# A change to a kernel

A Trainium2 kernel in raw Bass. Each change is traced through the code before it is run; then its result is given, and at the end why.

## The inputs

From the reference program:

~~~python
kernel_name = 'mk_dlrm_tower_d1_rec_r8_6da897'
~~~

The reference program's inputs, by name, type and shape:

~~~text
dense_ctx: float32 [2048, 16]
ids: int32 [2048, 39]
tbl_0: float32 [125000, 16]
tbl_1: float32 [125000, 16]
tbl_2: float32 [1250, 16]
tbl_3: float32 [125000, 16]
tbl_4: float32 [1000, 16]
tbl_5: float32 [1250, 16]
tbl_6: float32 [12500, 16]
tbl_7: float32 [1000, 16]
tbl_8: float32 [1000, 16]
tbl_9: float32 [125000, 16]
tbl_10: float32 [1250, 16]
tbl_11: float32 [1250, 16]
tbl_12: float32 [12500, 16]
tbl_13: float32 [1000, 16]
tbl_14: float32 [12500, 16]
tbl_15: float32 [1000, 16]
tbl_16: float32 [125000, 16]
tbl_17: float32 [125000, 16]
tbl_18: float32 [12500, 16]
tbl_19: float32 [12500, 16]
tbl_20: float32 [125000, 16]
tbl_21: float32 [1000, 16]
tbl_22: float32 [12500, 16]
tbl_23: float32 [12500, 16]
tbl_24: float32 [125000, 16]
tbl_25: float32 [12500, 16]
tbl_26: float32 [12500, 16]
tbl_27: float32 [12500, 16]
tbl_28: float32 [1250, 16]
tbl_29: float32 [12500, 16]
tbl_30: float32 [1000, 16]
tbl_31: float32 [1250, 16]
tbl_32: float32 [12500, 16]
tbl_33: float32 [1250, 16]
tbl_34: float32 [1000, 16]
tbl_35: float32 [12500, 16]
tbl_36: float32 [1000, 16]
tbl_37: float32 [1000, 16]
tbl_38: float32 [125000, 16]
W_top1: float32 [272, 512]
b_top1: float32 [512]
W_top2: float32 [512, 256]
b_top2: float32 [256]
W_top3: float32 [256, 1]
L0_rec_w0: float32 [39, 39, 128]
L0_rec_w1: float32 [39, 64, 128]
L0_rec_w2: float32 [39, 64, 128]
L0_rec_b0: float32 [128]
L0_rec_b1: float32 [128]
L0_rec_b2: float32 [128]
~~~

## The kernel

This version passes the check below. Lines that stand in the diff are not repeated here, as marked.

~~~python
from contextlib import ExitStack
import concourse.bass as bass
from concourse import mybir
P = 128
B = 2048
F = 39
D = 16
S = 128
HALF = S // 2
BT = B // P
LANES = 4
Q = D // LANES
CHUNK = LANES * P
CHUNKS = BT * Q
PARTS = 3
ROT = 3
ROWS0 = ROT * F
ROTATIONS = list(range(1, (F + 1) // 2)) + [0]
T0 = -(-len(ROTATIONS) // ROT)
T1 = (F + 1) // 2
# ... lines 21 to 28 stand in the diff
M1 = H1 // P
M2 = H2 // P
NB = 512
VOCAB = [125000, 125000, 1250, 125000, 1000, 1250, 12500, 1000, 1000, 125000, 1250, 1250, 12500, 1000, 12500,
         1000, 125000, 125000, 12500, 12500, 125000, 1000, 12500, 12500, 125000, 12500, 12500, 12500, 1250,
         12500, 1000, 1250, 12500, 1250, 1000, 12500, 1000, 1000, 125000]
ALU = mybir.AluOpType
ACT = mybir.ActivationFunctionType
# ... lines 37 to 47 stand in the diff
        def ps(name, shape, dt=F32):
# ... lines 49 to 108 stand in the diff
        s_h1r = sem("s_h1r")
        s_h2 = sem("s_h2")
        s_h2r = sem("s_h2r")
# ... lines 112 to 187 stand in the diff
                    pool.tensor_tensor(lanesum[:, :, :], r[:, :, 0:half], r[:, :, half:], ALU.add) \
                        .then_inc(s_add, 1)
                    pool.wait_ge(s_add, done + 1)
                else:
                    pool.tensor_tensor(lanesum[:, :, :], lanesum[:, :, :], r[:, :, 0:half], ALU.add) \
                        .then_inc(s_add, 1)
                    pool.wait_ge(s_add, done + 1)
                    pool.tensor_tensor(lanesum[:, :, :], lanesum[:, :, :], r[:, :, half:], ALU.add) \
                        .then_inc(s_add, 1)
                    pool.wait_ge(s_add, done + 2)
                pool.sem_inc(s_sum, 1)
# ... lines 199 to 273 stand in the diff
                act.wait_ge(s_xt, n + 1)
                wait_past(act, s_sel, I0 * n)
                nc.scalar.activation(x0parts[:, :], ps_xt[0:PARTS * F, :], ACT.Copy).then_inc(s_x0, 1)
            def stack_copy(n, made):
# ... lines 278 to 310 stand in the diff
            for q in range(Q):
                step(0, q)
# ... lines 313 to 327 stand in the diff
                    if m == 0:
                        wait_past(act, s_y, n)
                    nc.scalar.activation(hidden[:, M1 + m, :], z[:, :], ACT.Relu,
                                         bias=bt2_sb[:, m:m + 1]).then_inc(s_h2r, 1)
                act.wait_ge(s_y, n + 1)
                nc.scalar.activation(y_sb[0:1, bass.ds(NB * n, NB)], ps_z2[0:1, :], ACT.Copy).then_inc(s_yc, 1)
            mlp(0)
            with act.Fori(1, B // NB) as n:
                mlp(n)
        @block.tensor
        def _(pe):
            def transposes(n, q):
                wait_past(pe, s_x0, n)
                for d in range(LANES):
# ... lines 342 to 419 stand in the diff
                    for k in range(M1):
                        pe.wait_ge(s_h1r, M1 * n + k + 1)
                        last = nc.tensor.matmul(z[:, :], wt2_sb[:, k, P * m:P * (m + 1)], hidden[:, k, :],
                                                start=k == 0, stop=k == M1 - 1)
                    last.then_inc(s_h2, 1)
                wait_past(pe, s_yc, n)
                for k in range(M2):
                    pe.wait_ge(s_h2r, M2 * n + k + 1)
                    last = nc.tensor.matmul(ps_z2[0:1, :], wt3_sb[:, k:k + 1], hidden[:, M1 + k, :],
                                            start=k == 0, stop=k == M2 - 1)
                last.then_inc(s_y, 1)
            mlp(0)
            with pe.Fori(1, B // NB) as n:
                mlp(n)
def kernel(**inputs):
    import ml_dtypes
    import numpy as np
    import concourse.bacc as bacc
    from concourse.bass_utils import run_bass_kernel_spmd as run
    f32 = np.float32
    x = {k: np.asarray(v) for k, v in inputs.items()}
    w0 = x["L0_rec_w0"]
    w0a, w0b = np.zeros((P, T0, S), f32), np.zeros((P, T0, S), f32)
    sel = np.zeros((PARTS * F, 2 * I0, P), ml_dtypes.bfloat16)
    h = np.arange(F)
    rows = [part * F for part in range(PARTS)]
    for i in range(ROT):
        for r0 in rows:
            sel[r0 + h, 0, i * F + h] = 1
    for n, r in enumerate(ROTATIONS):
        t, i = divmod(n, ROT)
        k = (h + r) % F
        w0a[i * F + h, t] = w0[h, k]
        if r:
            w0b[i * F + h, t] = w0[k, h]
        for r0 in rows:
            sel[r0 + k, 1 + t, i * F + h] = 1
    def pairs(w):
        full = np.zeros((2 * T1, HALF, S), f32)
        full[:F] = w
        return np.ascontiguousarray(full.reshape(T1, P, S).transpose(1, 0, 2))
    swap = np.r_[HALF:S, 0:HALF]
    cin_bias = np.stack([x["L0_rec_b0"], x["L0_rec_b1"][swap], x["L0_rec_b2"]], axis=1)
    wt1 = x["W_top1"][np.r_[swap, S:S + S + DENSE]]
    arrays = {
        "ids": np.ascontiguousarray(x["ids"].reshape(BT, P, F)),
        "dense_t": np.ascontiguousarray(x["dense_ctx"].T),
        "sel": sel,
        "ident": np.eye(P, dtype=ml_dtypes.bfloat16),
        "w0a": w0a,
        "w0b": w0b,
        "w1": pairs(x["L0_rec_w1"][:, :, swap]),
        "w2": pairs(x["L0_rec_w2"]),
        "cin_bias": np.ascontiguousarray(cin_bias),
        "wt1": np.ascontiguousarray(wt1),
        "bt1": np.ascontiguousarray(x["b_top1"].reshape(M1, P).T),
        "wt2": x["W_top2"],
        "bt2": np.ascontiguousarray(x["b_top2"].reshape(M2, P).T),
        "wt3": np.ascontiguousarray(x["W_top3"].reshape(M2, P).T),
    }
    tables = {f"tbl_{f}": x[f"tbl_{f}"] for f in range(F)}
    nc = bacc.Bacc("TRN2", target_bir_lowering=False, num_devices=1)
    def dram(name, a):
        return nc.dram_tensor(name, a.shape, mybir.dt.from_np(a.dtype), kind="ExternalInput").ap()
    tbl_aps = [dram(f"tbl_{f}", tables[f"tbl_{f}"]) for f in range(F)]
    aps = {name: dram(name, a) for name, a in arrays.items()}
    out = nc.dram_tensor("out", (B, 1), F32, kind="ExternalOutput").ap()
    x0rows = nc.dram_tensor("x0rows", (2, 2 * T1, CHUNK), F32, kind="Internal").ap()
    dlrm_tower(nc, tbl_aps, x0rows=x0rows, out=out, **aps)
    arrays.update(tables)
    r = run(nc, [arrays], core_ids=[0])
    return r.results[0]["out"]
~~~

## The check

Each version is built for the chip and then run in the instruction-level simulator with its race detector on. The run must end, and the outputs must be finite and agree with the reference within bounds. A version can fail by a data race, a semaphore race, a deadlock, NaN or inf, wrong values, a read of memory that it has not written, or a refusal by the build. The simulator fills memory that was never written with NaN and refuses most reads of bytes that still belong to an earlier tile.

## Change 1, to the kernel above

~~~diff
--- before.py
+++ after.py
@@ -21,8 +21,12 @@
 I0 = (T0 + 1) // 2
 I1 = T1 // 2
 TWICE = 4
-ITEMS = I0 + 2 * I1
-RING = 6
+PRODS = 6
+SPLITS = 6
+SPLIT_PLACE = 7
+SELECT_PLACE = 5
+STACK_PLACE = 9
+LAG = 3
 H1 = 512
 H2 = 256
 DENSE = 16
@@ -37,11 +41,31 @@
 F32 = mybir.dt.float32
 BF16 = mybir.dt.bfloat16
 I32 = mybir.dt.int32
-assert I0 % 2 == 0 and I1 % 2 == 0 and ITEMS % RING == 0 and Q % 2 == 0
+F32R = mybir.dt.float32r
+WHOLE, V, G = "whole", "V", "G"
+KINDS1 = [G, V, G, V, G, V, G, V, G]
+KINDS2 = [G, V, G, G, V, G, G, V, G]
+LAYER1 = [(1, j, kind) for j, kind in enumerate([WHOLE] + KINDS1)]
+LAYER0 = [(0, j, WHOLE) for j in range(I0)]
+LAYER2 = [(2, j, kind) for j, kind in enumerate([WHOLE] + KINDS2)]
+ITEMS = LAYER1 + LAYER0 + LAYER2
+LAST_ITEMS = LAYER1 + LAYER2
+def count(items, kinds):
+    return sum(kind in kinds for _, _, kind in items)
+NI = len(ITEMS)
+NS = count(ITEMS, (V, G))
+NV = count(ITEMS, (V,))
+NG = count(ITEMS, (G,))
+SPLIT_AT = [k for k, (_, _, kind) in enumerate(ITEMS) if kind != WHOLE]
+SW = 2 * (I1 - 1)
+assert I0 % 2 == 0 and Q % 2 == 0 and NI % PRODS == 0 and NS % SPLITS == 0
 def wait_past(eng, sem, value):
     if not isinstance(value, int) or value > 0:
         eng.wait_ge(sem, value)
-def dlrm_tower(nc, tables, ids, dense_t, sel, ident, w0a, w0b, w1, w2, cin_bias, wt1, bt1, wt2, bt2, wt3, x0rows, out):
+def first_item(c):
+    return I0 + NI * c
+def dlrm_tower(nc, tables, ids, dense_t, sel, ident, w0a, w0b, w1, w2, cin_bias, wt1, bt1, wt2, bt2, wt3,
+               x0rows, out):
     with ExitStack() as ctx:
         def sb(name, shape, dt=F32):
             return ctx.enter_context(nc.sbuf_tensor(name, shape, dt))
@@ -49,60 +73,75 @@
             return ctx.enter_context(nc.psum_tensor(name, shape, dt))
         def sem(name):
             return ctx.enter_context(nc.semaphore(name))
-        sel_sb = sb("sel_sb", [PARTS * F, 2 * I0, P], BF16)
+        sel_buf = sb("sel_buf", [P, I0 * P])
         ident_sb = sb("ident_sb", [P, P], BF16)
-        w0a_sb = sb("w0a_sb", [P, T0, S])
-        w0b_sb = sb("w0b_sb", [P, T0, S])
         w0_sb = sb("w0_sb", [P, T0, S])
-        w1_sb = sb("w1_sb", [P, T1, S])
-        w2_sb = sb("w2_sb", [P, T1, S])
+        w1_sb = sb("w1_sb", [P, 2, S])
+        w2_sb = sb("w2_sb", [P, 2, S])
+        w_hi = sb("w_hi", [P, 2, SW, S], F32R)
+        w_lo = sb("w_lo", [P, 2, SW, S], F32R)
         cb_sb = sb("cb_sb", [P, 3])
-        wt1_sb = sb("wt1_sb", [P, 2, H1])
-        wt1d_sb = sb("wt1d_sb", [DENSE, H1])
-        dense_sb = sb("dense_sb", [DENSE, B])
-        wt2_sb = sb("wt2_sb", [P, M1, H2])
         wt3_sb = sb("wt3_sb", [P, M2])
         bt1_sb = sb("bt1_sb", [P, M1])
         bt2_sb = sb("bt2_sb", [P, M2])
         ids_sb = sb("ids_sb", [P, F], I32)
         emb = sb("emb", [P, F, D])
-        rem = sb("rem", [P, F, D])
-        rem2 = sb("rem2", [P, F, D])
         parts = sb("parts", [P, D, PARTS * F], BF16)
         x0parts = sb("x0parts", [PARTS * F, CHUNK], BF16)
         x0stack = sb("x0stack", [P, CHUNK])
-        x0rep = sb("x0rep", [P, I1 + TWICE, 2, CHUNK])
-        hidden = x0rep[:, 0:I1, :, :].rearrange("p a b n -> p (a b) n")
-        maps1 = sb("maps1", [P, CHUNK])
-        maps2 = sb("maps2", [P, CHUNK])
-        prod = sb("prod", [P, RING, 2, CHUNK])
+        x0rep = sb("x0rep", [P, TWICE + I1, 2, CHUNK])
+        prod = sb("prod", [P, PRODS, 2, CHUNK])
+        hi = sb("hi", [P, SPLITS, 2, CHUNK], F32R)
+        lo = sb("lo", [P, SPLITS, 2, CHUNK], F32R)
         direct = sb("direct", [P, 2, 2, CHUNK])
         lanesum = sb("lanesum", [P, 2, CHUNK // 2])
         logit = sb("logit", [P, 2, B])
-        y_sb = sb("y_sb", [1, B])
-        ps_sel = ps("ps_sel", [P, 2, 2, CHUNK])
+        ps_sel = ps("ps_sel", [P, 2, CHUNK])
+        maps1 = ps("maps1", [P, CHUNK])
+        maps2 = ps("maps2", [P, CHUNK])
         ps_z0 = ps("ps_z0", [P, CHUNK])
         ps_z1 = ps("ps_z1", [P, CHUNK])
         ps_z2 = ps("ps_z2", [P, CHUNK])
         ps_xt = ps("ps_xt", [P, CHUNK], BF16)
+        sel_sb = sel_buf[0:PARTS * F, :].bitcast(BF16).rearrange("p (g m) -> p g m", m=P)
+        stage0 = prod[:, 0:2, :, :].rearrange("p a b n -> p (a b n)")[:, 0:2 * T0 * S] \
+            .rearrange("p (a g m) -> p a g m", a=2, m=S)
+        stage = x0rep[:, 0:5, :, :].rearrange("p a b n -> p (a b n)")[:, 0:2 * SW * S] \
+            .rearrange("p (a g m) -> p a g m", a=2, m=S)
+        once = x0rep[:, TWICE:2 * TWICE, :, :].rearrange("p a b n -> p (a b n)")
+        dense_sb = once[0:DENSE, 0:B]
+        wt1_sb = once[:, B:B + 2 * H1].rearrange("p (k m) -> p k m", k=2)
+        wt2_sb = once[:, B + 2 * H1:B + 2 * H1 + M1 * H2].rearrange("p (k m) -> p k m", k=M1)
+        wt1d_sb = sel_buf[0:DENSE, 0:H1]
+        hidden = x0rep[:, 2 * TWICE:, :, :].rearrange("p a b n -> p (a b) n")
+        y_sb = direct[0:1, :, :, :].rearrange("p a b n -> p (a b n)")
+        ps_h1 = (ps_sel[:, 0, :], ps_sel[:, 1, :], maps1[:, :], maps2[:, :])
+        s_ids = sem("s_ids")
         s_cin_w = sem("s_cin_w")
+        s_mlp_c = sem("s_mlp_c")
         s_mlp_w = sem("s_mlp_w")
-        s_ids = sem("s_ids")
+        s_store = sem("s_store")
+        s_rep = [sem(f"s_rep{j}") for j in range(I1)]
         s_gather = sem("s_gather")
         s_w0 = sem("s_w0")
+        s_whi = sem("s_whi")
+        s_wlo = sem("s_wlo")
         s_step = sem("s_step")
         s_split = sem("s_split")
         s_xt = sem("s_xt")
         s_x0 = sem("s_x0")
         s_sel = sem("s_sel")
         s_stack = sem("s_stack")
-        s_store = sem("s_store")
-        s_rep = [sem(f"s_rep{j}") for j in range(I1)]
         s_prod = sem("s_prod")
+        s_hi = sem("s_hi")
+        s_lov = sem("s_lov")
+        s_log = sem("s_log")
         s_used = sem("s_used")
-        s_relu0 = sem("s_relu0")
-        s_relu1 = sem("s_relu1")
-        s_relu2 = sem("s_relu2")
+        s_maps1 = sem("s_maps1")
+        s_maps2 = sem("s_maps2")
+        s_direct0 = sem("s_direct0")
+        s_direct1 = sem("s_direct1")
+        s_direct2 = sem("s_direct2")
         s_add = sem("s_add")
         s_sum = sem("s_sum")
         s_h1 = sem("s_h1")
@@ -112,76 +151,102 @@
         s_y = sem("s_y")
         s_yc = sem("s_yc")
         s_out = sem("s_out")
-        CIN_LOADS = 7
-        MLP_LOADS = 7
+        CIN_LOADS = 9
         ADDS = 2 * Q
         block = ctx.enter_context(nc.Block())
-        def base(c):
-            return I0 + ITEMS * c
         def pair(parity, j):
-            return x0rep[:, I1 + j if parity and j < TWICE else j, :, :]
+            return x0rep[:, j if parity and j < TWICE else TWICE + j, :, :]
+        def wait_lo(eng, kind, c, items, k):
+            if kind == V:
+                eng.wait_ge(s_lov, NV * c + count(items[:k + 1], (V,)))
+            else:
+                eng.wait_ge(s_log, NG * c + count(items[:k + 1], (G,)))
+        def wait_split_free(eng, c, items, k):
+            before = count(items[:k], (V, G)) - SPLITS
+            if before >= 0:
+                at = [i for i, (_, _, kind) in enumerate(items) if kind != WHOLE][before]
+                eng.wait_ge(s_used, first_item(c) + at + 1)
+            elif not isinstance(c, int) or c > 0:
+                eng.wait_ge(s_used, first_item(c - 1) + SPLIT_AT[before + NS] + 1)
+        def split_slot(items, k):
+            return count(items[:k], (V, G)) % SPLITS
+        def make_lo(eng, op, c, items, k, done):
+            slot = split_slot(items, k)
+            eng.wait_ge(s_hi, NS * c + count(items[:k + 1], (V, G)))
+            wait_split_free(eng, c, items, k)
+            op(lo[:, slot, :, :], prod[:, (I0 + k) % PRODS, :, :], hi[:, slot, :, :].bitcast(F32),
+               ALU.subtract).then_inc(done, 1)
         @block.sync
         def _(sp):
             def replicate(n, parity):
                 sp.wait_ge(s_stack, n + 1)
                 sp.nop(nofuse=True)
                 if not isinstance(n, int) or n > 1:
-                    sp.wait_ge(s_prod, base(n - 1))
+                    sp.wait_ge(s_prod, first_item(n - 1))
                     sp.nop(nofuse=True)
                 sp.dma_start(x0rows[parity], x0stack[0:2 * T1, :]).then_inc(s_store, 16)
                 sp.wait_ge(s_store, 16 * (n + 1))
                 sp.nop(nofuse=True)
                 for j in range(I1):
                     if not isinstance(n, int) or n > 0:
-                        sp.wait_ge(s_prod, base(n - 1) + j + 1 + (0 if j < TWICE else I1 + I0))
+                        sp.wait_ge(s_prod, first_item(n - 1) + j + 1 + (0 if j < TWICE else I1 + I0))
                         sp.nop(nofuse=True)
                     for i in range(2):
                         rows = x0rows[parity, 4 * j + i:4 * j + i + 3:2, :]
                         sp.dma_start(pair(parity, j)[HALF * i:HALF * (i + 1), :, :],
                                      rows[None, :, :].broadcast_to([HALF, 2, CHUNK])).then_inc(s_rep[j], 16)
-            def next_ids(t):
-                sp.wait_ge(s_gather, 16 * F * (t + 1))
+            def load_ids(t):
+                sp.wait_ge(s_gather, 16 * F * t)
                 sp.nop(nofuse=True)
-                sp.dma_start(ids_sb[:, :], ids[bass.ds(t + 1, 1), :, :].rearrange("o p f -> (o p) f")) \
+                sp.dma_start(ids_sb[:, :], ids[bass.ds(t, 1), :, :].rearrange("o p f -> (o p) f")) \
                     .then_inc(s_ids, 16)
+            def step(t, q):
+                replicate(Q * t + q + 1, (q + 1) % 2)
             sp.dma_start(ids_sb[:, :], ids[0]).then_inc(s_ids, 16)
-            for dst, src in ((sel_sb[:, :, :], sel), (ident_sb[:, :], ident), (w0a_sb[:, :, :], w0a),
-                             (w0b_sb[:, :, :], w0b), (w1_sb[:, :, :], w1), (w2_sb[:, :, :], w2),
-                             (cb_sb[:, :], cin_bias)):
+            for dst, src in ((stage[:, 0, :, :], w1[:, 2:, :]), (stage[:, 1, :, :], w2[:, 2:, :]),
+                             (stage0[:, 0, :, :], w0a), (stage0[:, 1, :, :], w0b),
+                             (sel_sb, sel), (ident_sb[:, :], ident), (w1_sb[:, :, :], w1[:, 0:2, :]),
+                             (w2_sb[:, :, :], w2[:, 0:2, :]), (cb_sb[:, :], cin_bias)):
                 sp.dma_start(dst, src).then_inc(s_cin_w, 16)
-            for dst, src in ((wt1_sb[:, :, :], wt1[0:2 * P, :].rearrange("(k p) m -> p k m", p=P)),
-                             (wt1d_sb[:, :], wt1[2 * P:, :]), (dense_sb[:, :], dense_t),
-                             (wt2_sb[:, :, :], wt2.rearrange("(k p) m -> p k m", p=P)),
-                             (wt3_sb[:, :], wt3), (bt1_sb[:, :], bt1), (bt2_sb[:, :], bt2)):
-                sp.dma_start(dst, src).then_inc(s_mlp_w, 16)
+            for dst, src in ((wt3_sb[:, :], wt3), (bt1_sb[:, :], bt1), (bt2_sb[:, :], bt2)):
+                sp.dma_start(dst, src).then_inc(s_mlp_c, 16)
+            load_ids(1)
+            sp.wait_ge(s_wlo, 2)
             replicate(0, 0)
-            next_ids(0)
-            for q in range(Q):
-                replicate(q + 1, (q + 1) % 2)
-            with sp.Fori(1, BT - 1) as t:
-                next_ids(t)
-                for q in range(Q):
-                    replicate(Q * t + q + 1, (q + 1) % 2)
+            step(0, 0)
+            step(0, 1)
+            with sp.Fori(0, BT - 2) as t:
+                load_ids(t + 2)
+                for q in range(2, Q):
+                    step(t, q)
+                for q in range(2):
+                    step(t + 1, q)
+            for q in range(2, Q):
+                step(BT - 2, q)
             for q in range(Q - 1):
-                replicate(Q * (BT - 1) + q + 1, (q + 1) % 2)
+                step(BT - 1, q)
+            sp.wait_ge(s_prod, first_item(CHUNKS - 1))
+            sp.dma_start(dense_sb, dense_t).then_inc(s_mlp_w, 16)
+            sp.dma_start(wt1_sb, wt1[0:2 * P, :].rearrange("(k p) m -> p k m", p=P)).then_inc(s_mlp_w, 16)
+            sp.dma_start(wt2_sb, wt2.rearrange("(k p) m -> p k m", p=P)).then_inc(s_mlp_w, 16)
+            sp.wait_ge(s_sel, I0 * CHUNKS)
+            sp.dma_start(wt1d_sb, wt1[2 * P:, :]).then_inc(s_mlp_w, 16)
             sp.wait_ge(s_yc, B // NB)
-            sp.dma_start(out.rearrange("b o -> o b"), y_sb[:, :]).then_inc(s_out, 16)
+            sp.dma_start(out.rearrange("b o -> o b"), y_sb).then_inc(s_out, 16)
             sp.wait_ge(s_out, 16)
         @block.gpsimd
         def _(pool):
-            def gather(t):
-                pool.wait_ge(s_ids, 16 * (t + 1))
-                pool.nop(nofuse=True)
-                for f in range(F):
+            def gather(t, fields):
+                for f in fields:
                     pool.indirect_dma_start(
                         emb[:, f, :], None, tables[f][:, :],
                         bass.IndirectOffsetOnAxis(ap=ids_sb[:, f:f + 1], axis=0)).then_inc(s_gather, 16)
             def lane_sums(t, q):
                 c, half = Q * t + q, CHUNK // 2
                 r = direct[:, q % 2, :, :]
-                pool.wait_ge(s_relu0, 3 * (c + 1))
-                pool.wait_ge(s_relu1, 3 * (c + 1))
-                pool.wait_ge(s_relu2, c + 1)
+                pool.wait_ge(s_direct0, c + 1)
+                pool.wait_ge(s_direct1, c + 1)
+                pool.wait_ge(s_direct2, c + 1)
                 done = ADDS * t + (2 * q - 1 if q else 0)
                 wait_past(pool, s_add, done)
                 if q == 0:
@@ -199,75 +264,129 @@
                 if q == Q - 1:
                     pool.tensor_tensor(logit[:, :, bass.ds(P * t, P)], lanesum[:, :, 0:P], lanesum[:, :, P:half],
                                        ALU.add).then_inc(s_add, 1)
-            gather(0)
-            def tile(t):
-                pool.wait_ge(s_split, t + 1)
-                gather(t + 1)
-                for q in range(Q):
-                    lane_sums(t, q)
-            tile(0)
-            with pool.Fori(1, BT - 1) as t:
-                tile(t)
-            for q in range(Q):
-                lane_sums(BT - 1, q)
+            def step(t, q, tile=None, fields=(), items=ITEMS):
+                c = Q * t + q
+                mine = [k for k, (_, _, kind) in enumerate(items) if kind == G]
+                late = [k for k in mine if items[k][0] == 2]
+                fields = list(fields)
+                for k in mine:
+                    if k == late[0]:
+                        if q:
+                            lane_sums(t, q - 1)
+                        elif not isinstance(t, int) or t > 0:
+                            lane_sums(t - 1, Q - 1)
+                        if fields:
+                            pool.wait_ge(s_ids, 16 * (tile + 1))
+                            pool.nop(nofuse=True)
+                            pool.wait_ge(s_split, tile)
+                            pool.nop(nofuse=True)
+                            gather(tile, fields[:3])
+                            fields = fields[3:]
+                    make_lo(pool, pool.tensor_tensor, c, items, k, s_log)
+                    if k in late and fields:
+                        take = -(-len(fields) // (len(late) - late.index(k)))
+                        gather(tile, fields[:take])
+                        fields = fields[take:]
+                assert not fields
+            quarters = [range(F * i // 4, F * (i + 1) // 4) for i in range(4)]
+            pool.wait_ge(s_ids, 16)
+            gather(0, range(F))
+            step(0, 0, 1, range(0, F // 2))
+            step(0, 1, 1, range(F // 2, F))
+            with pool.Fori(0, BT - 2) as t:
+                step(t, 2, t + 2, quarters[0])
+                step(t, 3, t + 2, quarters[1])
+                step(t + 1, 0, t + 2, quarters[2])
+                step(t + 1, 1, t + 2, quarters[3])
+            step(BT - 2, 2)
+            step(BT - 2, 3)
+            for q in range(Q - 1):
+                step(BT - 1, q)
+            step(BT - 1, Q - 1, items=LAST_ITEMS)
+            lane_sums(BT - 1, Q - 1)
         @block.vector
         def _(dve):
             def split(t):
                 dve.wait_ge(s_gather, 16 * F * (t + 1))
-                steps = ((emb, None), (rem, emb), (rem2, rem))
-                for i, (src, before) in enumerate(steps):
+                for i in range(PARTS):
+                    part = parts[:, :, F * i:F * (i + 1)].rearrange("p d f -> p f d")
                     if i:
-                        dve.wait_ge(s_step, 5 * t + 2 * i - 1)
-                        nc.vector.tensor_tensor(
-                            src[:, :, :], before[:, :, :],
-                            parts[:, :, F * (i - 1):F * i].rearrange("p d f -> p f d"),
-                            ALU.subtract).then_inc(s_step, 1)
                         dve.wait_ge(s_step, 5 * t + 2 * i)
-                    last = nc.vector.tensor_copy(parts[:, :, F * i:F * (i + 1)].rearrange("p d f -> p f d"),
-                                                 src[:, :, :])
-                    last.then_inc(s_step, 1)
-                dve.wait_ge(s_step, 5 * t + 5)
+                    nc.vector.tensor_copy(part, emb[:, :, :]).then_inc(s_step, 1)
+                    dve.wait_ge(s_step, 5 * t + 2 * i + 1)
+                    if i < PARTS - 1:
+                        nc.vector.tensor_tensor(emb[:, :, :], emb[:, :, :], part, ALU.subtract) \
+                            .then_inc(s_step, 1)
                 nc.vector.sem_inc(s_split, 1)
-            def product(item, slot, tiles, in0, in1):
-                wait_past(dve, s_used, item + 1 - RING)
-                nc.vector.tensor_tensor(prod[:, slot, 0:tiles, :], in0, in1, ALU.mult).then_inc(s_prod, 1)
+            def wait_prod_free(c, items, k):
+                if k >= PRODS:
+                    c, items, k = c, items, k - PRODS
+                elif isinstance(c, int) and c == 0:
+                    wait_past(dve, s_used, I0 + k - PRODS + 1)
+                    return
+                else:
+                    c, items, k = c - 1, ITEMS, NI + k - PRODS
+                kind = items[k][2]
+                if kind == WHOLE:
+                    dve.wait_ge(s_used, first_item(c) + k + 1)
+                else:
+                    wait_lo(dve, kind, c, items, k)
             def twice(x):
                 return x[:, None, :].broadcast_to([P, 2, CHUNK])
-            def layer0(n, first, slot):
+            def rotate(n, j, slot):
                 dve.wait_ge(s_stack, n + 1)
-                for k in range(I0):
-                    dve.wait_ge(s_sel, I0 * n + k + 1)
-                    if k == 0:
-                        args = (1, x0stack[:, None, :], ps_sel[:, 0, 1:2, :])
-                    else:
-                        args = (2, twice(x0stack), ps_sel[:, k % 2, :, :])
-                    product(first + k, (slot + k) % RING, *args)
-            def wide(c, parity, first, off, maps, ready, value):
-                dve.wait_ge(ready, value)
-                for j in range(I1):
-                    dve.wait_ge(s_rep[j], 32 * (c + 1))
-                    product(first + j, (I0 + off + j) % RING, 2, pair(parity, j), twice(maps))
-            def step(t, q, last=False):
+                dve.wait_ge(s_sel, I0 * n + j + 1)
+                if j == 0:
+                    nc.vector.tensor_tensor(prod[:, slot, 0, :], x0stack[:, :], ps_sel[:, 1, :],
+                                            ALU.mult).then_inc(s_prod, 1)
+                else:
+                    nc.vector.tensor_tensor(prod[:, slot, :, :], twice(x0stack), ps_sel[:, :, :],
+                                            ALU.mult).then_inc(s_prod, 1)
+            def product(c, parity, items, k):
+                layer, j, _ = items[k]
+                slot = (I0 + k) % PRODS
+                wait_prod_free(c, items, k)
+                if layer == 0:
+                    rotate(c + 1, j, slot)
+                    return
+                if j == 0:
+                    dve.wait_ge(s_maps1 if layer == 1 else s_maps2, 2 * (c + 1))
+                dve.wait_ge(s_rep[j], 32 * (c + 1))
+                nc.vector.tensor_tensor(prod[:, slot, :, :], pair(parity, j), twice(maps1 if layer == 1 else maps2),
+                                        ALU.mult).then_inc(s_prod, 1)
+            def step(t, q, items=ITEMS, split_next=False):
                 c = Q * t + q
-                wide(c, q % 2, base(c), 0, maps1, s_relu0, 3 * c + 2)
-                if q == Q - 2 and not last:
-                    dve.wait_ge(s_xt, c + 2)
-                    split(t + 1)
-                if not (last and q == Q - 1):
-                    layer0(c + 1, base(c) + I1, I0 + I1)
-                off = I1 if last and q == Q - 1 else I1 + I0
-                wide(c, q % 2, base(c) + off, off, maps2, s_relu1, 3 * c + 2)
+                for k in range(len(items)):
+                    product(c, q % 2, items, k)
+                    if k >= LAG and items[k - LAG][2] == V:
+                        make_lo(dve, nc.vector.tensor_tensor, c, items, k - LAG, s_lov)
+                    if k < LAG and (not isinstance(c, int) or c > 0) and ITEMS[NI + k - LAG][2] == V:
+                        make_lo(dve, nc.vector.tensor_tensor, c - 1, ITEMS, NI + k - LAG, s_lov)
+                    if k == SPLIT_PLACE and split_next:
+                        dve.wait_ge(s_xt, c + 2)
+                        split(t + 1)
+            dve.wait_ge(s_cin_w, 16 * CIN_LOADS)
+            nc.vector.tensor_tensor(w0_sb[:, :, :], stage0[:, 0, :, :], stage0[:, 1, :, :], ALU.add) \
+                .then_inc(s_w0, 1)
+            for layer in range(2):
+                dve.wait_ge(s_whi, layer + 1)
+                nc.vector.tensor_tensor(w_lo[:, layer, :, :], stage[:, layer, :, :],
+                                        w_hi[:, layer, :, :].bitcast(F32), ALU.subtract).then_inc(s_wlo, 1)
             split(0)
-            dve.wait_ge(s_cin_w, 16 * CIN_LOADS)
-            nc.vector.tensor_tensor(w0_sb[:, :, :], w0a_sb[:, :, :], w0b_sb[:, :, :], ALU.add).then_inc(s_w0, 1)
-            layer0(0, 0, 0)
+            dve.wait_ge(s_w0, 1)
+            for j in range(I0):
+                rotate(0, j, j)
             for q in range(Q):
-                step(0, q)
+                step(0, q, split_next=q == 2)
             with dve.Fori(1, BT - 1) as t:
                 for q in range(Q):
-                    step(t, q)
-            for q in range(Q):
-                step(BT - 1, q, last=True)
+                    step(t, q, split_next=q == 2)
+            for q in range(Q - 1):
+                step(BT - 1, q)
+            step(BT - 1, Q - 1, items=LAST_ITEMS)
+            for k in range(len(LAST_ITEMS) - LAG, len(LAST_ITEMS)):
+                if LAST_ITEMS[k][2] == V:
+                    make_lo(dve, nc.vector.tensor_tensor, CHUNKS - 1, LAST_ITEMS, k, s_lov)
         @block.scalar
         def _(act):
             def x0_copy(n):
@@ -278,33 +397,49 @@
                 act.wait_ge(s_sel, I0 * n + 1)
                 wait_past(act, s_prod, made)
                 wait_past(act, s_store, 16 * n)
-                nc.scalar.activation(x0stack[:, :], ps_sel[:, 0, 0, :], ACT.Copy).then_inc(s_stack, 1)
-            def relu(z, layer, lo, maps, dest, done):
-                other = HALF - lo
+                nc.scalar.activation(x0stack[:, :], ps_sel[:, 0, :], ACT.Copy).then_inc(s_stack, 1)
+            def relu_maps(z, layer, rows, maps, contracted, done):
+                act.wait_ge(s_used, contracted)
                 for at in (0, HALF):
-                    nc.scalar.activation(maps[at:at + HALF, :], z[lo:lo + HALF, :], ACT.Relu,
-                                         bias=cb_sb[lo:lo + HALF, layer:layer + 1]).then_inc(done, 1)
-                nc.scalar.activation(dest[other:other + HALF, :], z[other:other + HALF, :], ACT.Relu,
-                                     bias=cb_sb[other:other + HALF, layer:layer + 1]).then_inc(done, 1)
+                    nc.scalar.activation(maps[at:at + HALF, :], z[rows:rows + HALF, :], ACT.Relu,
+                                         bias=cb_sb[rows:rows + HALF, layer:layer + 1]).then_inc(done, 1)
+            def relu_direct(z, layer, rows, parity, done):
+                nc.scalar.activation(direct[rows:rows + HALF, parity, 0, :], z[rows:rows + HALF, :], ACT.Relu,
+                                     bias=cb_sb[rows:rows + HALF, layer:layer + 1]).then_inc(done, 1)
             def relu0(n, parity, contracted, summed):
+                relu_maps(ps_z0, 0, 0, maps1, contracted, s_maps1)
+                wait_past(act, s_sum, summed)
+                relu_direct(ps_z0, 0, HALF, parity, s_direct0)
+            def relu2(c, parity, contracted):
                 act.wait_ge(s_used, contracted)
-                wait_past(act, s_sum, summed)
-                relu(ps_z0, 0, 0, maps1, direct[:, parity, 0, :], s_relu0)
-            def step(t, q, last=False):
+                nc.scalar.activation(direct[:, parity, 1, :], ps_z2[:, :], ACT.Relu,
+                                     bias=cb_sb[:, 2:3]).then_inc(s_direct2, 1)
+            def round_hi(c, items, k):
+                act.wait_ge(s_prod, first_item(c) + k + 1)
+                wait_split_free(act, c, items, k)
+                nc.scalar.activation(hi[:, split_slot(items, k), :, :], prod[:, (I0 + k) % PRODS, :, :],
+                                     ACT.Copy).then_inc(s_hi, 1)
+            def step(t, q, items=ITEMS):
                 c = Q * t + q
-                more = not (last and q == Q - 1)
-                skip = 0 if more else I0
-                if more:
-                    x0_copy(c + 1)
-                    stack_copy(c + 1, base(c))
-                act.wait_ge(s_used, base(c) + I1)
-                relu(ps_z1, 1, HALF, maps2, direct[:, q % 2, 0, :], s_relu1)
-                if more:
-                    relu0(c + 1, (q + 1) % 2, base(c) + I1 + I0, c)
-                act.wait_ge(s_used, base(c) + ITEMS - skip)
-                nc.scalar.activation(direct[:, q % 2, 1, :], ps_z2[:, :], ACT.Relu,
-                                     bias=cb_sb[:, 2:3]).then_inc(s_relu2, 1)
+                more = items is ITEMS
+                for k, (layer, j, kind) in enumerate(items):
+                    if kind != WHOLE:
+                        round_hi(c, items, k)
+                    if layer == 1 and j == 3 and (not isinstance(c, int) or c > 0):
+                        relu2(c - 1, (q + 1) % 2, first_item(c))
+                    if layer == 1 and j == 4 and more:
+                        x0_copy(c + 1)
+                    if layer == 1 and j == STACK_PLACE and more:
+                        stack_copy(c + 1, first_item(c))
+                    if layer == 1 and j == I1 - 1:
+                        relu_maps(ps_z1, 1, HALF, maps2, first_item(c) + I1, s_maps2)
+                    if layer == 2 and j == 2:
+                        relu_direct(ps_z1, 1, 0, q % 2, s_direct1)
+                    if layer == 2 and j == 4 and more:
+                        relu0(c + 1, (q + 1) % 2, first_item(c) + I1 + I0, c)
             act.wait_ge(s_cin_w, 16 * CIN_LOADS)
+            for layer in range(2):
+                nc.scalar.activation(w_hi[:, layer, :, :], stage[:, layer, :, :], ACT.Copy).then_inc(s_whi, 1)
             x0_copy(0)
             stack_copy(0, 0)
             relu0(0, 0, I0, 0)
@@ -313,15 +448,17 @@
             with act.Fori(1, BT - 1) as t:
                 for q in range(Q):
                     step(t, q)
-            for q in range(Q):
-                step(BT - 1, q, last=True)
-            act.wait_ge(s_mlp_w, 16 * MLP_LOADS)
+            for q in range(Q - 1):
+                step(BT - 1, q)
+            step(BT - 1, Q - 1, items=LAST_ITEMS)
+            relu2(CHUNKS - 1, 1, first_item(CHUNKS - 1) + len(LAST_ITEMS))
+            act.wait_ge(s_mlp_c, 16 * 3)
             def mlp(n):
                 for m in range(M1):
                     act.wait_ge(s_h1, M1 * n + m + 1)
                     if m == 0:
                         wait_past(act, s_h2, M2 * n)
-                    nc.scalar.activation(hidden[:, m, :], ps_sel[:, m // 2, m % 2, :], ACT.Relu,
+                    nc.scalar.activation(hidden[:, m, :], ps_h1[m], ACT.Relu,
                                          bias=bt1_sb[:, m:m + 1]).then_inc(s_h1r, 1)
                 for m, z in enumerate((ps_z0, ps_z1)):
                     act.wait_ge(s_h2, M2 * n + m + 1)
@@ -342,78 +479,91 @@
                     last = nc.tensor.transpose(ps_xt[0:PARTS * F, P * d:P * (d + 1)],
                                                parts[:, LANES * q + d, :], ident_sb[:, :])
                 last.then_inc(s_xt, 1)
-            def select(g):
+            def select(n, g, made):
+                if g == 0:
+                    pe.wait_ge(s_x0, n + 1)
+                    wait_past(pe, s_stack, n)
+                if g == 1:
+                    pe.wait_ge(s_stack, n + 1)
+                wait_past(pe, s_prod, made)
                 for i in range(2):
-                    last = nc.tensor.matmul(ps_sel[:, g % 2, i, :], sel_sb[:, 2 * g + i, :], x0parts[:, :],
+                    last = nc.tensor.matmul(ps_sel[:, i, :], sel_sb[:, 2 * g + i, :], x0parts[:, :],
                                             start=True, stop=True)
                 last.then_inc(s_sel, 1)
-            def select0(n, k, made):
-                if k == 0:
-                    pe.wait_ge(s_x0, n + 1)
-                    wait_past(pe, s_stack, n)
-                if k == 2:
-                    pe.wait_ge(s_stack, n + 1)
-                wait_past(pe, s_prod, made)
-                select(k)
-            def contract(item, slot, w, tiles, z, first, final):
+            def whole(item, slot, w, tiles, z, first, final):
                 pe.wait_ge(s_prod, item + 1)
                 for i, tile in enumerate(tiles):
                     last = nc.tensor.matmul(z[:, :], w[:, tile, :], prod[:, slot, i, :],
                                             start=first and i == 0, stop=final and i == len(tiles) - 1)
                 last.then_inc(s_used, 1)
-            def layer0(n, item, slot):
-                wait_past(pe, s_relu0, 3 * n)
-                for k in range(I0):
-                    tiles = (0,) if k == 0 else (2 * k - 1, 2 * k)
-                    contract(item + k, (slot + k) % RING, w0_sb, tiles, ps_z0, k == 0, k == I0 - 1)
-            def step(t, q, last=False):
+            def layer0(n, j, item, slot):
+                if j == 0:
+                    wait_past(pe, s_direct0, n)
+                whole(item, slot, w0_sb, (0,) if j == 0 else (2 * j - 1, 2 * j), ps_z0, j == 0, j == I0 - 1)
+            def contract(c, items, k):
+                layer, j, kind = items[k]
+                item, slot = first_item(c) + k, (I0 + k) % PRODS
+                if layer == 0:
+                    layer0(c + 1, j, item, slot)
+                    return
+                z, w = (ps_z1, w1_sb) if layer == 1 else (ps_z2, w2_sb)
+                if j == 0:
+                    wait_past(pe, s_direct1 if layer == 1 else s_direct2, c)
+                if kind == WHOLE:
+                    whole(item, slot, w, (0, 1), z, j == 0, False)
+                    return
+                at, row = split_slot(items, k), layer - 1
+                tiles = (2 * j - 2, 2 * j - 1)
+                pe.wait_ge(s_hi, NS * c + count(items[:k + 1], (V, G)))
+                for i, tile in enumerate(tiles):
+                    for w in (w_lo, w_hi):
+                        nc.tensor.matmul(z[:, :], w[:, row, tile, :], hi[:, at, i, :], start=False, stop=False)
+                wait_lo(pe, kind, c, items, k)
+                for i, tile in enumerate(tiles):
+                    last = nc.tensor.matmul(z[:, :], w_hi[:, row, tile, :], lo[:, at, i, :],
+                                            start=False, stop=j == I1 - 1 and i == 1)
+                last.then_inc(s_used, 1)
+            def step(t, q, items=ITEMS):
                 c = Q * t + q
-                n = c + 1
-                more = not (last and q == Q - 1)
-                b = base(c)
+                more = items is ITEMS
                 if more:
                     if q == Q - 1:
                         pe.wait_ge(s_split, t + 2)
-                    transposes(n, (q + 1) % Q)
-                wait_past(pe, s_relu1, 3 * c)
-                before = {3: 0, 4: 1, 8: 2, 9: 3}
-                for j in range(I1):
-                    if more and j in before:
-                        k = before[j]
-                        select0(n, k, b if k < 2 else b + I1 + k - 1)
-                    contract(b + j, (I0 + j) % RING, w1_sb, (2 * j, 2 * j + 1), ps_z1, j == 0, j == I1 - 1)
-                if more:
-                    layer0(n, b + I1, I0 + I1)
-                    b = b + I0
-                wait_past(pe, s_relu2, c)
-                for j in range(I1):
-                    slot = (I0 + I1 + (I0 if more else 0) + j) % RING
-                    contract(b + I1 + j, slot, w2_sb, (2 * j, 2 * j + 1), ps_z2, j == 0, j == I1 - 1)
+                    transposes(c + 1, (q + 1) % Q)
+                for k in range(len(items)):
+                    g = k - SELECT_PLACE
+                    if more and 0 <= g < I0:
+                        select(c + 1, g, first_item(c) if g == 0 else first_item(c) + I1 + g)
+                    contract(c, items, k)
             pe.wait_ge(s_cin_w, 16 * CIN_LOADS)
             pe.wait_ge(s_split, 1)
             transposes(0, 0)
-            for k in range(I0):
-                select0(0, k, k - 1)
+            for g in range(I0):
+                select(0, g, g)
             pe.wait_ge(s_w0, 1)
-            layer0(0, 0, 0)
+            for j in range(I0):
+                layer0(0, j, j, j)
+            pe.wait_ge(s_wlo, 2)
             for q in range(Q):
                 step(0, q)
             with pe.Fori(1, BT - 1) as t:
                 for q in range(Q):
                     step(t, q)
-            for q in range(Q):
-                step(BT - 1, q, last=True)
-            pe.wait_ge(s_mlp_w, 16 * MLP_LOADS)
+            for q in range(Q - 1):
+                step(BT - 1, q)
+            step(BT - 1, Q - 1, items=LAST_ITEMS)
+            pe.wait_ge(s_mlp_c, 16 * 3)
+            pe.wait_ge(s_mlp_w, 16 * 4)
             pe.wait_ge(s_add, ADDS * BT)
-            pe.wait_ge(s_relu2, CHUNKS)
+            pe.wait_ge(s_direct2, CHUNKS)
             def mlp(n):
                 cols = bass.ds(NB * n, NB)
+                wait_past(pe, s_h1r, M1 * n)
                 for m in range(M1):
-                    wait_past(pe, s_h1r, M1 * n)
-                    z, ms = ps_sel[:, m // 2, m % 2, :], slice(P * m, P * (m + 1))
+                    ms = slice(P * m, P * (m + 1))
                     for k in range(2):
-                        nc.tensor.matmul(z, wt1_sb[:, k, ms], logit[:, k, cols], start=k == 0, stop=False)
-                    nc.tensor.matmul(z, wt1d_sb[:, ms], dense_sb[:, cols], start=False, stop=True) \
+                        nc.tensor.matmul(ps_h1[m], wt1_sb[:, k, ms], logit[:, k, cols], start=k == 0, stop=False)
+                    nc.tensor.matmul(ps_h1[m], wt1d_sb[:, ms], dense_sb[:, cols], start=False, stop=True) \
                         .then_inc(s_h1, 1)
                 wait_past(pe, s_h2r, M2 * n)
                 for m, z in enumerate((ps_z0, ps_z1)):
~~~

### Trace

1. Hunks in order.
- Constants: PRODS=6, SPLITS=6, places 7/5/9, LAG=3.
- Item lists with kinds WHOLE/V/G, `first_item`, the NI/NS/NV/NG counts.
- SBUF: `sel_buf`, `w_hi`, `w_lo`, `hi`, `lo`. Staging views are laid over `prod`, `x0rep`, `sel_buf` and `direct`. `maps1`/`maps2` move to PSUM and `ps_sel` shrinks to two banks.
- Semaphores: s_whi, s_wlo, s_hi, s_lov, s_log, s_maps*, s_direct*, s_mlp_c.
- SP: staged loads, ids one tile ahead, late MLP loads.
- Pool: part of the `lo` work, with gathers spread over steps.
- DVE: in-place split of `emb`, products, the other `lo` work.
- ACT: rounding to `hi`, relus moved.
- PE: three-term products, selects at k=5..8, MLP banks `ps_h1`.

2. Counts. `ROTATIONS` has 20 entries, so T0=7, T1=20, I0=4, I1=10. NI=24, NS=18, NV=4+3=7, NG=5+6=11, SW=18. 24%6=0 and 18%6=0, so the asserts hold. The split items are 1..9 and 15..23. CIN_LOADS=9 matches nine pairs in the load list.

3. Space, bytes per partition:
- sel_buf 2048, ident 256, w0 3584, w1 1024, w2 1024: 7936.
- w_hi and w_lo, 18432 each: 44800.
- cb, wt3, bt1, bt2, ids 200: 45000.
- emb 2496, parts 3744, x0parts 1024, x0stack 2048: 54312.
- x0rep 57344: 111656. prod, hi and lo, 24576 each: 185384.
- direct 8192, lanesum 2048, logit 16384: 212008.

The Trainium skill's SBUF page puts the usable part at about 208 KiB. That leaves about 800 bytes, and rounding the small tensors to 32 bytes takes under 100. PSUM: 2+1+1+3 banks plus one for `ps_xt`, half filled, which fits in eight.

4. Overlays.
- `stage` is 4608 words in `x0rep` slots 0..4 (5120 words). `replicate(0,0)` writes slots 4..13, behind `sp.wait_ge(s_wlo, 2)`, and s_wlo follows s_whi, so both readers are done.
- `stage0` is 1792 words in prod slots 0..1. `rotate(0, 0, 0)` comes after `dve.wait_ge(s_w0, 1)`.
- `once` is 2048+1024+1024=4096 words, exactly slots 4..7. The last chunk, 63, has parity 1 and reads slots 0..3 and 8..13; chunk 62's reads are closed by `sp.wait_ge(s_prod, first_item(CHUNKS - 1))`.
- `wt1d_sb` over sel waits for all 256 selects.
- `y_sb` over `direct` is written after s_y, and PE waited `s_add` 128 first.

5. Operand rules. `twice(maps1)` gives VectorE one PSUM input beside SBUF `pair`; `rotate` likewise has one. ACT writes fp32 to PSUM, a 4-byte dtype. Pool's `tensor_tensor` instructions touch only `prod`, `hi`, `lo`, `direct`, `lanesum` and `logit`, all SBUF. Split matmuls have F32R on both sides, from tensors written as F32R by ACT, DVE or Pool.

6. Does `select` collide in two banks? Group 1 of chunk c+1 waits `s_stack` n+1 and s_prod first_item(c)+11, which is rotation 0, item 10, finished. Groups 2 and 3 wait for items 11 and 12. Group 0 waits first_item(c), and rotations of chunk c lie before that. ACT's `stack_copy` reads bank 0 before group 1 may write. Ordered on each bank.

7. Does PE's wait at k=6 close a cycle? PE has contracted 0..5 and needs product 10. Product 10 needs lo 4 (V, made at DVE k=7) and s_stack. `stack_copy` runs at ACT j=9, after round_hi(9), which is split index 8 and needs item 3 used: done. round_hi(7) and (8) need items 1 and 2 used. ACT then blocks in `relu_maps` until item 9 is used.
Meanwhile group 1 runs; DVE makes product 11 (needs lo 5, Pool) and lo 8 (hi 8 made, item 2 used). Group 2, product 12 (lo 6), then group 3 follow. Items 6..9 need lo 6, 7, 8, 9; Pool's lo 7 needs item 1 used and lo 9 needs item 3. All arrive, so the chain moves.

8. Ring across chunks. Layer 2 V items are 16, 19, 22. Product k waits for lo of k-6, made at k-3 or earlier. For item 22, lo comes at k=1 of the next chunk; it needs hi 22 and item 16 used (index 16, before=10), whose lo came at k=19. Product 4 of the next chunk reuses that slot, three trips later. In chunk 0, product k=2 waits `s_used` 1, slot (4+2)%6=0, right. A lo waits s_hi, so freeing prod by lo also covers ACT's read of it.

9. The `hi` and `lo` slots. Index 6, item 7, waits item 1 used; negative `before` takes `SPLIT_AT[before + NS]` of chunk c-1, e.g. item 1 waits item 18, index 12, slot 0. PE's s_used follows its lo matmuls, hence the lo maker's read of `hi` as well.

10. Relus. maps1 for c+1 is written after s_used first_item(c)+14, when all layer-1 products of c are consumed. maps2 is written after first_item(c)+10, when chunk c-1 is wholly consumed. z0, z1, z2 restart behind s_direct0/1/2. Dropping s_maps waits at PE is covered: a product that PE consumes has waited `2 * (c + 1)` on the maps.
`direct` parity reuse: `relu0(c+1)` waits s_sum ≥ c, so chunk c-1 is summed. Pool does that sum before item 15 of step c, after ACT's relu2(c-1) at j=3, while ACT needs it only at item 18. No cycle.

11. Gathers and split. `split` has five increments per tile: copy, subtract, copy, subtract, copy, with waits 5t+1..5t+5 between them. So in-place `emb` is ordered, and s_split follows 5t+5. At step (t,2) DVE k=7 needs s_xt 4t+4 (PE's transposes at the start of that step) and all of tile t+1, the last of it gathered by Pool in step (t,1). Pool then waits s_split t+2 before item 15, after DVE k=7. Quarters sum to 39 fields, and tile 1 is split 19+20 over (0,0) and (0,1).
`load_ids(t+2)` waits 16·39·(t+2), i.e. tiles 0..t+1 gathered, so ids are not overwritten early. The initial gather drops its nop but keeps its wait ahead of every gather on that queue.

12. Replicas. For n=1, j=0 waits first_item(0)+1; j≥4 waits j+15, the layer-2 product. Parity slots were last read by chunk n-2, ended by first_item(n-1). Each s_rep[j] batch of 32 is consumed before the next is issued, so no wait is met by a mixture.

13. Last chunk. LAST_ITEMS has 20 items; layer 2 starts at k=10 and split counts are unchanged. Item 18 is V and is made by the trailing loop; earlier ones fall at k-3. Pool's trips run (0,0)..(15,3), matching PE's and DVE's 64 chunks. `relu2` waits for all 20.

14. MLP. `ps_h1` banks are reached after s_direct2=64; every m of `mlp(n)` comes after a wait for M1·n relus. `hidden` in slots 8..10 is written after all products.

15. Values. hi·w_lo + hi·w_hi + lo·w_hi omits only lo·w_lo, second order in the rounding. The w1/w2 offsets agree: tile 2j-2 in `w_hi` is source tile 2j.

16. Weighing. No place left a cycle or an unordered access. The riskiest new access is ACT's write of PSUM `maps1` beside DVE's reads, closed by `act.wait_ge(s_used, contracted)`. Remaining doubt lies with the few hundred spare bytes and the F32R operands at build. The expected result is a pass.

Verdict before the run: it passes the check (chance of passing: 83 in 100).

### Result

The version deadlocked.

~~~text
DeadlockException: Deadlock detected!
simulate(): machine quiescent with 23 timeline(s) still parked — deadlock:
  core 0 I-1861: parked on SemWait { wait: SyncWait { sync_type: semaphore, id: 126, ant_name: Some("s_hi"), wait_mode: sem_ge_imm, wait_value: Some(1144), wait_reg: None }, receive_overhead_ns: 8 }
  core 0 I-3512: parked on SemWait { wait: SyncWait { sync_type: semaphore, id: 131, ant_name: Some("s_maps2"), wait_mode: sem_ge_imm, wait_value: Some(128), wait_reg: None }, receive_overhead_ns: 11 }
  core 0 I-4606: parked on SemWait { wait: SyncWait { sync_type: semaphore, id: 129, ant_name: Some("s_used"), wait_mode: sem_ge_imm, wait_value: Some(1526), wait_reg: None }, receive_overhead_ns: 8 }
  core 0 I-7221: parked on SemWait { wait: SyncWait { sync_type: semaphore, id: 127, ant_name: Some("s_lov"), wait_mode: sem_ge_imm, wait_value: Some(445), wait_reg: None }, receive_overhead_ns: 29 }
[cut]
~~~

## Trying a fix

The uncut part of the message names four parked waits, all in chunk 63, where first_item is 1516. PE waits `s_lov` 445 = 7·63+4, the `lo` of item 8. ACT waits `s_used` 1526, item 9 contracted, before writing `maps2`. DVE waits `s_maps2` 128 in product 10. Pool waits `s_hi` 1144 = 18·63+10, item 11, downstream of these. DVE makes `lo` 8 only after product 8+`LAG` = 11, so DVE, PE and ACT form a cycle. With ITEMS, places 10 to 13 are rotations and need no `maps2`; `step(BT - 1, Q - 1, items=LAST_ITEMS)` removes them. The repair must make the pending layer-1 `lo` before product 10 in that step only. Doing it in DVE's loop keeps the item kinds and leaves the trailing loop right.

~~~diff
--- before.py
+++ after.py
@@ -358,6 +358,11 @@
                 c = Q * t + q
                 for k in range(len(items)):
+                    if items is LAST_ITEMS and k == I1:
+                        for i in range(I1 - LAG, I1):
+                            if items[i][2] == V:
+                                make_lo(dve, nc.vector.tensor_tensor, c, items, i, s_lov)
                     product(c, q % 2, items, k)
-                    if k >= LAG and items[k - LAG][2] == V:
+                    early = items is LAST_ITEMS and I1 <= k < I1 + LAG
+                    if k >= LAG and not early and items[k - LAG][2] == V:
                         make_lo(dve, nc.vector.tensor_tensor, c, items, k - LAG, s_lov)
                     if k < LAG and (not isinstance(c, int) or c > 0) and ITEMS[NI + k - LAG][2] == V:
~~~

`lo` 8 now needs only `hi` 8 and item 2 contracted; ACT reaches both before `relu_maps`. PE can then finish items 8 and 9, ACT writes `maps2`, and product 10 starts. Each V item still gets one increment, in order: 2, 4, 6, 8, 12, 15, 18. The remaining risk is the final drain and the MLP, which the deadlock hid: their overlays on `x0rep`, `direct` and the PSUM banks, and the final bounds on the values. Recounted, their waits hold, so a pass is likely. Chance of passing: 88 in 100.

The patched version passed the check.

The pass confirms that the cycle in chunk 63 is gone, that the drain and the MLP finish, and that the values agree; the patched version was not run on a chip. It cures the fault and gives up no overlap, since product 10 needs `lo` 8 anyway. "The repair must make" is too strong: by the code, turning item 8 from V to G in `KINDS1` would also take it out of DVE's queue.

## Why change 1 failed

The deciding rule is that VectorE takes its instructions in program order, a strict FIFO by the Trainium skill's PSUM page: work placed behind an unmet wait on that queue cannot supply what the wait needs. In `ITEMS` the four rotations stood between the layers and needed no `maps2`, so `lo` 8 was issued at k = 11 in time. A chip would hang too, since the semaphore cycle is in the program (not run).

The trace in hindsight. Step 13 went wrong at "earlier ones fall at k-3": it took the lag as harmless without asking which waits come before it in this list. The direction is also reversed, since the `lo` of item k is made at k+3. The counts in that step hold.

Counts were checked, but the order of DVE's waits with layer 0 removed was not. Step 7 had traced the same dependence for `ITEMS`, and step 10 noted that maps2 "is written after first_item(c)+10" without asking what PE needed to reach that count.

Repeating step 7 with `LAST_ITEMS = LAYER1 + LAYER2` would have shown that product 10 runs `dve.wait_ge(s_maps1 if layer == 1 else s_maps2, 2 * (c + 1))` before `make_lo` for item 8. The patched version turns that order round. Step 16's "No place left a cycle" fell with it.

To carry over. When deferred work is made a fixed number of items late, and a shortened final list removes the items between two dependent layers, retrace each engine's waits for that list; check that whatever the next layer's first wait needs from that same engine, directly or through other engines, is issued before it.
